# A change to a kernel

A Trainium2 kernel in raw Bass. Each change is traced through the code before it is run; then its result is given, and at the end why.

## The inputs

The reference program's inputs, by name, type and shape:

~~~text
x: float32 [4, 512, 512]
ctx_1024: float32 [4, 512, 256]
L0_attn_w_atten: float32 [1536, 512]
L0_attn_w_proj: float32 [512, 512]
L0_xattn_Wq: float32 [128, 256]
L0_xattn_bq: float32 [128]
L0_xattn_Wk: float32 [128, 256]
L0_xattn_bk: float32 [128]
L0_ffn_W_router: float32 [512, 8]
L0_ffn_We_gate: float32 [8, 512, 352]
L0_ffn_We_up: float32 [8, 512, 352]
L0_ffn_We_down: float32 [8, 352, 512]
L0_ffn_Ws_gate: float32 [512, 704]
L0_ffn_Ws_up: float32 [512, 704]
L0_ffn_Ws_down: float32 [704, 512]
~~~

## The kernel

This version passes the check below. Parts that the changes do not touch are left out, as marked.

~~~python
from contextlib import ExitStack
import numpy as np
import concourse.bass as bass
from concourse import mybir
P = 128
F32 = mybir.dt.float32
F32R = mybir.dt.float32r
I32 = mybir.dt.int32
ALU = mybir.AluOpType
ACT = mybir.ActivationFunctionType
AX_X = mybir.AxisListType.X
BATCHES, TOKENS, DIM = 4, 512, 512
CTX = 256
HEADS, HDIM = 16, 32
EXPERTS, EDIM = 8, 352
SHARED = 2
SLOTS = EXPERTS + SHARED
TT = TOKENS // P
TILES = BATCHES * TT
CC = DIM // P
GROUPS = HEADS * HDIM // P
GH = P // HDIM
STEPS = GROUPS * TT
BT = 256
BA = BT // P
BLOCKS = BATCHES * TOKENS // BT
ROUTED_BLOCKS = 2 * BLOCKS + EXPERTS - 1
SLOT_COLS = (ROUTED_BLOCKS + 1) * BA
GU_SIZE, D_SIZE = SLOTS * 2 * DIM * EDIM, SLOTS * EDIM * DIM
EXP_LAG, DIVIDE_LAG, TURN_LAG, WEIGH_LAG = 1, 2, 3, 4
HCHUNKS = [(f * P, min(P, EDIM - f * P)) for f in range((EDIM + P - 1) // P)]
NF = len(HCHUNKS)
# ... lines 33 to 36 left out
def build(nc, x, ctxT, waT, wpT, wqT, wkT, bq, bk, wr, we, cosT, sinT, out):
    with ExitStack() as stack:
        def sb(name, shape, dt=F32):
            return stack.enter_context(nc.sbuf_tensor(name, shape, dt))
# ... lines 41 to 47 left out
        first_i = sb("first_i", [P, EXPERTS + 1], I32)
        xn3_d = nc.dram_tensor("xn3_d", [BATCHES * TOKENS, DIM], F32).ap()
        token_d = nc.dram_tensor("token_d", [SLOT_COLS * P, 1], I32).ap()
        y_d = nc.dram_tensor("y_d", [(ROUTED_BLOCKS + 1) * BT, DIM], F32).ap()
        attention = stack.enter_context(ExitStack())
        def sb(name, shape, dt=F32):
            return attention.enter_context(nc.sbuf_tensor(name, shape, dt))
# ... lines 55 to 67 stand in the diff
        mx = sb("mx", [P, 2, GH])
        nb = sb("nb", [P, 2, GH])
        sums = sb("sums", [P, 2, GH])
        rsum = sb("rsum", [P, 2, GH])
        ctx_sb = sb("ctx_sb", [P, CTX // P, TOKENS])
        wp_sb = sb("wp_sb", [P, CC, DIM])
# ... lines 74 to 94 left out
        r_sc = sb("r_sc", [P, TT, EXPERTS])
        r_t = sb("r_t", [P, TT, EXPERTS])
        r_m = sb("r_m", [P, TT])
        r_oh = sb("r_oh", [P, TT, EXPERTS])
        attention.close()
        def sb(name, shape, dt=F32):
# ... lines 101 to 110 stand in the diff
        h_lo = sb("h_lo", [P, NF, BT], F32R)
        y_sb = sb("y_sb", [P, BA, DIM])
        class Path:
            def __init__(self, name):
                self.x = sb(name + "_x", [P, BA, DIM])
                self.xT_hi = sb(name + "_xT_hi", [P, CC, BT], F32R)
                self.xT_lo = sb(name + "_xT_lo", [P, CC, BT], F32R)
                self.x_loaded = sem(name + "_x_loaded")
                self.x_turned = sem(name + "_x_turned")
                self.xT_hi_done = sem(name + "_xT_hi_done")
                self.xT_done = sem(name + "_xT_done")
                self.gu_mm = sem(name + "_gu_mm")
                self.sg_done = sem(name + "_sg_done")
                self.h_done = sem(name + "_h_done")
                self.h_hi_done = sem(name + "_h_hi_done")
                self.hT_done = sem(name + "_hT_done")
                self.y_mm = sem(name + "_y_mm")
                self.y_out = sem(name + "_y_out")
        shared = Path("shared")
        picked = sb("picked", [P, 2, 2, DIM])
        pick_i = sb("pick_i", [P, 2, 2], I32)
        tri = sb("tri", [P, P])
        ones = sb("ones", [P, P])
# ... lines 134 to 139 left out
        tots = sb("tots", [P, TILES, EXPERTS])
        before = sb("before", [P, TILES + 1, EXPERTS])
        steps = sb("steps", [P, EXPERTS, BLOCKS - 1])
# ... lines 143 to 145 left out
        first_row = sb("first_row", [P, EXPERTS])
        row = sb("row", [P, TILES, EXPERTS])
        row_k = sb("row_k", [P, 2, TILES])
        place_lo = sb("place_lo", [P, 2, TILES], I32)
        place_hi = sb("place_hi", [P, 2, TILES], I32)
        place_i = sb("place_i", [P, 2, TILES], I32)
        routed = Path("routed")
# ... lines 153 to 158 stand in the diff
        E_MAX, E_EXP, E_DIVIDE, E_TURN, E_COPY = 1, 2, 3, 4, 5
        MIXES = {18: (0,), 19: (1,), 20: (2,), 21: (3,)}
        LN3_TURNS = {24: (0, 1), 26: (2, 3)}
# ... lines 162 to 171 stand in the diff
            group, at = divmod(place, 2 * TT)
            return ((group + 1, QK_PLACES[at]),) if at in QK_PLACES and group + 1 < GROUPS else ()
        x_loaded = sem("x_loaded")
# ... lines 175 to 192 left out
        stacked = sem("stacked")
# ... lines 194 to 203 left out
        proj_mm = sem("proj_mm")
        proj_added = sem("proj_added")
# ... lines 206 to 220 left out
        r_shift = sem("r_shift")
        r_exp = sem("r_exp")
        raw_loaded = sem("raw_loaded")
        hi_made = sem("hi_made")
        lo_made = sem("lo_made")
# ... lines 226 to 228 left out
        count_mm = sem("count_mm")
        d_link = sem("d_link")
# ... lines 231 to 246 left out
        STACK = 2 * 3 * GH * 16
        ROUTER_LINKS = 19
        def weight_chunks(gu, d):
            return ([gu[:, i:i + 2, :] for i in range(0, 2 * CC, 2)] +
                    [d[:, 0:NF - 1, :], d[0:HCHUNKS[-1][1], NF - 1, :]])
        WC = CC + 2
        RAW = 3 * 16
# ... lines 254 to 264 left out
        def _(sp):
            sp.dma_start(acc[:, 0:TT, :], x_v[0]).then_inc(x_loaded, 16)
            def load_context(p):
                sp.wait_ge(aT_done, p * TT)
                sp.dma_start(ctx_sb[:], ctx_v[:, bass.ds(p * NCTX, NCTX), :]).then_inc(ctx_loaded, 16)
            def stack_heads(b, g):
                for i, (stacks, parts) in enumerate(((qs, (rope_b, rope_b, rope_a)), (ks, (rope_b, rope_a, rope_b)))):
                    sp.wait_ge(rope_done, b * (2 * GROUPS) + (2 * g + i + 1))
                    for j, part in enumerate(parts):
                        for h in range(GH):
                            sp.dma_start(stacks[j * HDIM:(j + 1) * HDIM, g % 2, h, :].bitcast(F32),
                                         part[i][h * HDIM:(h + 1) * HDIM, :]).then_inc(stacked, 16)
            def store_xn3(p, ln):
                sp.wait_ge(ln_xn, ln * TT + TT)
                sp.dma_start(xn3_v[:, bass.ds(p * TT, TT), :], xn[:]).then_inc(xn3_stored, 16)
# ... lines 280 to 286 left out
                                 (acc[:, TT:TILES, :], x[TT * P:, :].rearrange("(t p) d -> p t d", p=P))])]
            for loaded, moves in loads:
                if loaded is w_loaded:
# ... lines 290 to 300 stand in the diff
                    stack_heads(b + 1, 0)
            beside(0, None)
            with sp.Fori(1, BATCHES - 1) as b:
                beside(b, b - 1)
# ... lines 305 to 331 stand in the diff
            def store_blocks(e):
                lo, hi = block_range(sp, e)
                with sp.Fori(lo, hi) as j:
                    sp.wait_ge(routed.y_out, j * BA + (BA + 2))
                    sp.dma_start(y_d[bass.ds(j * BT, BT), :].rearrange("(a p) d -> p a d", p=P), y_sb[:])\
                        .then_inc(y_stored, 16)
            with sp.Fori(0, EXPERTS - 1) as e:
# ... lines 339 to 342 left out
            with sp.Fori(total, ROUTED_BLOCKS + 1) as j:
                sp.dma_start(y_d[bass.ds(j * BT, BT), :].rearrange("(a p) d -> p a d", p=P),
                             zero_row[:].unsqueeze(1).to_broadcast([P, BA, DIM])).then_inc(y_stored, 16)
            with sp.Fori(0, BLOCKS) as j:
                sp.wait_ge(shared.x_turned, j * BA + (BLOCKS + 1) * BA)
                load_tokens((j + 1) % BLOCKS)
                sp.wait_ge(tile_done, j + 1)
                sp.dma_start(out_v[:, bass.ds(j * BA, BA), :], acc[:, bass.ds(j * BA, BA), :]).then_inc(stored, 16)
            sp.wait_ge(stored, 16 * BLOCKS)
        @block.gpsimd
        def _(pool):
# ... lines 354 to 376 left out
            pool.wait_ge(r_link, BATCHES * ROUTER_LINKS)
            pool.wait_ge(xn3_stored, 16 * BATCHES + 1)
            nc.gpsimd.memset(table_zero[:], 0).then_inc(consts_b, 1)
            nc.gpsimd.memset(tri[:], 1.0).then_inc(zeroed, 1)
# ... lines 381 to 416 left out
            with pool.Fori(0, BLOCKS) as j:
# ... lines 418 to 420 left out
                nc.gpsimd.tensor_copy(pick_i[:], slot_i[:, :, bass.ds(j * BA, BA)]).then_inc(pick_copied, 1)
# ... lines 422 to 429 left out
        def _(act):
            def copy_turned(dst, ln, tiles):
                for t in tiles:
                    act.wait_ge(ln_tr, ln * TT + t + 1)
                    nc.scalar.copy(dst[:, :, t * P:(t + 1) * P],
                                   ps[:, X_BANK + t % 2, :].rearrange("p (c n) -> p c n", c=CC)).then_inc(ln_xnT, 1)
# ... lines 436 to 442 left out
            def copy_probsT(b, n, h):
# ... lines 444 to 447 left out
                nc.scalar.copy(probsT[n % 2][:, h, 0:w], ps[:, T_BANK + h % 2, 0:w]).then_inc(pT_done, 1)
            def copy_yT(b, n):
                if n % TT == TT - 1:
                    act.wait_ge(pv_mm, b * STEPS + n + 1)
                    nc.scalar.copy(yT[:, n // TT, :], ps[:, O_BANK, :]).then_inc(yT_done, 1)
            def cross(p, ln, place):
                if place == CTX_QK + 1:
                    for i, dst in enumerate((q2, k2)):
                        act.wait_ge(qk2_mm, p * 2 + i + 1)
                        nc.scalar.activation(dst[:], ps[:, X_BANK + i, :], ACT.Identity, bias=bias_sb[:, i:i + 1],
                                             scale=1.0).then_inc(qk2_done, 1)
                copy_turned(xn_xT, ln, LN2_TURNS.get(place - 1, ()))
                for t in ENERGIES.get(place - E_EXP, ()):
                    act.wait_ge(e_nb, p * TT + t + 1)
                    nc.scalar.activation(att[:, t % 2, :], ps[:, X_BANK + t % 2, :], ACT.Exp, bias=a_nb[:, t:t + 1],
                                         scale=1.0, accum_out=a_sums[:, t:t + 1]).then_inc(e_exp, 1)
                for t in ENERGIES.get(place - E_COPY, ()):
                    act.wait_ge(aT_mm, p * TT + t + 1)
                    nc.scalar.copy(attT[:, :, t * P:(t + 1) * P],
                                   ps[:, X_BANK + t % 2, :].rearrange("p (c n) -> p c n", c=TT)).then_inc(aT_done, 1)
                copy_turned(xn_xT, ln + 1, LN3_TURNS.get(place - 1, ()))
# ... lines 469 to 474 stand in the diff
                    nc.scalar.copy(v_sb[:, t, :], ps[:, X_BANK + t % 2, :]).then_inc(v_done, 1)
                for r in range(STEPS + WEIGH_LAG):
                    for h in range(GH):
# ... lines 478 to 481 left out
                        for place in places(r, h):
                            if p is not None:
                                cross(p, b * 3 - 1, place)
# ... lines 485 to 490 stand in the diff
            attend(0, None)
            act.wait_ge(w_loaded, 16 * W_LOADS)
# ... lines 493 to 533 stand in the diff
            with act.Fori(0, EXPERTS // 2) as pair:
                for k in range(2):
                    split(pair * 2 + (k + 2), k)
                    lo, hi = block_range(act, pair * 2 + k)
                    with act.Fori(lo, hi) as j:
                        silu(routed, j)
# ... lines 540 to 542 left out
        def _(pe):
            pe.wait_ge(consts, 3)
            def turn_ln(ln, tiles, free):
                for t in tiles:
# ... lines 547 to 551 left out
                    for c in range(CC):
                        last = nc.tensor.transpose(ps[:, X_BANK + t % 2, c * P:(c + 1) * P], xn[:, t, c * P:(c + 1) * P],
                                                   ident[:])
                    last.then_inc(ln_tr, 1)
            def project_qk(b, g, i):
                e = 2 * g + i
                if not isinstance(b, int) or b or e:
                    pe.wait_ge(qk_used, b * (2 * GROUPS) + e)
                for c in range(CC):
                    col = i * DIM + g * P
                    last = nc.tensor.matmul(ps[:, QK_BANK, :], wa_sb[:, c, col:col + P], xnT[:, c, :],
                                            start=(c == 0), stop=(c == CC - 1))
                last.then_inc(qk_mm, 1)
            def scores(b, n, h):
                g, i = divmod(n, TT)
                w = max((i + 1) * P, 2 * P)
                if h == 0:
                    pe.wait_ge(stacked, b * (GROUPS * STACK) + (g + 1) * STACK)
# ... lines 570 to 574 left out
            def turn_probs(b, n, h):
# ... lines 576 to 578 left out
                for j in range(n % TT + 1):
                    last = nc.tensor.transpose(ps[:, T_BANK + h % 2, j * P:(j + 1) * P],
                                               probs[n % TT][:, h, j * P:(j + 1) * P], ident[:])
                last.then_inc(pT_mm, 1)
            def weigh(b, n, j):
# ... lines 584 to 588 left out
                for h in range(GH):
                    last = nc.tensor.matmul(ps[h * HDIM:(h + 1) * HDIM, O_BANK, i * P:(i + 1) * P],
# ... lines 591 to 595 left out
            def project_out(p, free):
# ... lines 597 to 599 left out
                for t in range(TT):
                    if t >= 2:
                        pe.wait_ge(proj_added, p * TT + t - 1)
                    for c in range(CC):
                        last = nc.tensor.matmul(ps[:, X_BANK + t % 2, :], yT[:, c, t * P:(t + 1) * P], wp_sb[:, c, :],
                                                start=(c == 0), stop=(c == CC - 1))
                    last.then_inc(proj_mm, 1)
            def cross(p, ln, place, free=None):
                if place == CTX_QK:
                    pe.wait_ge(ctx_loaded, p * 16 + 16)
                    pe.wait_ge(free[0], free[1])
                    for i, w in enumerate((wq_sb, wk_sb)):
                        for c in range(NCTX):
                            last = nc.tensor.matmul(ps[:, X_BANK + i, :], w[:, c, :], ctx_sb[:, c, :],
# ... lines 614 to 623 left out
                for t in ENERGIES.get(place - E_TURN, ()):
                    pe.wait_ge(a_ready, p * TT + t + 1)
                    for c in range(TT):
                        last = nc.tensor.transpose(ps[:, X_BANK + t % 2, c * P:(c + 1) * P],
                                                   att[:, t % 2, c * P:(c + 1) * P], ident[:])
                    last.then_inc(aT_mm, 1)
                for t in MIXES.get(place, ()):
# ... lines 631 to 634 left out
                    for c in range(TT):
                        last = nc.tensor.matmul(ps[:, X_BANK + t % 2, :], xn_xT[:, c, t * P:(t + 1) * P], attT[:, c, :],
# ... lines 637 to 639 left out
                if place == ROUTE:
                    pe.wait_ge(ln_xnT, (ln + 1) * TT + TT)
                    for t in range(TT):
                        for c in range(CC):
                            last = nc.tensor.matmul(ps[:, X_BANK, t * EXPERTS:(t + 1) * EXPERTS],
                                                    xn_xT[:, c, t * P:(t + 1) * P], wr_sb[:, c, :],
                                                    start=(c == 0), stop=(c == CC - 1))
                    last.then_inc(r_mm, 1)
            def attend(b, p, last=False):
# ... lines 649 to 652 left out
                for t in range(TT):
                    if t >= 2:
                        pe.wait_ge(v_done, b * TT + t - 1)
                    elif p is not None:
                        pe.wait_ge(proj_added, p * TT + TT - 1 + t)
# ... lines 658 to 690 left out
            attend(0, None)
            pe.wait_ge(w_loaded, 16 * W_LOADS)
            with pe.Fori(1, BATCHES - 1) as b:
# ... lines 694 to 739 stand in the diff
            pe.wait_ge(shared.y_out, (BLOCKS + 1) * BA)
            pe.wait_ge(slots_ready, 1)
            with pe.Fori(0, EXPERTS // 2) as pair:
                for k in range(2):
                    pe.wait_ge(lo_made, pair * (2 * WC) + WC * (k + 2))
# ... lines 745 to 749 left out
            pe.wait_ge(routed.xT_done, total * BA + BA)
            pe.wait_ge(routed.y_out, total * BA + BA)
            pass_wait(pe)
            pe.wait_ge(lo_made, SLOTS * WC)
# ... lines 754 to 756 left out
        def _(dve):
# ... lines 758 to 760 left out
            def normalise(b, ln, stored):
                pass_wait(dve)
                for t in range(TT):
                    nc.vector.bn_stats(stats[:, t, :], acc[:, bass.ds(b * TT + t, 1), :]
                                       .rearrange("p o d -> p (o d)")).then_inc(ln_stats, 1)
                per = 2 * TT
                dve.wait_ge(ln_stats, ln * per + TT)
                pass_wait(dve)
                for t in range(TT):
                    nc.vector.bn_aggr(mv[:, t, :], stats[:, t, :]).then_inc(ln_stats, 1)
                dve.wait_ge(ln_stats, ln * per + per)
                nc.vector.tensor_scalar(veps[:], mv[:, :, 1], EPS, None, ALU.add).then_inc(ln_var, 1)
                if not isinstance(ln, int) or ln:
                    dve.wait_ge(ln_tr, ln * TT)
                if stored is not None:
                    dve.wait_ge(xn3_stored, stored)
                dve.wait_ge(ln_rstd, ln + 1)
                for t in range(TT):
                    nc.vector.tensor_scalar(xn[:, t, :], acc[:, bass.ds(b * TT + t, 1), :]
                                            .rearrange("p o d -> p (o d)"), mv[:, t, 0:1], rstd[:, t:t + 1],
                                            ALU.subtract, ALU.mult).then_inc(ln_xn, 1)
            swap = [i ^ 1 for i in range(32)]
            ROPE_LINKS = 5
            def rope(b, g, i):
                e = 2 * g + i
                if not isinstance(b, int) or b or g:
                    dve.wait_ge(stacked, b * (GROUPS * STACK) + g * STACK)
                links = b * (2 * GROUPS * ROPE_LINKS) + e * ROPE_LINKS
                raw, low, high = ps[:, QK_BANK, :], rope_a[i], rope_b[i]
# ... lines 790 to 823 left out
            def add_to_residual(b, tiles, ready, added):
                for t in tiles:
                    dve.wait_ge(ready, b * TT + t + 1)
                    tile = acc[:, bass.ds(b * TT + t, 1), :].rearrange("p o d -> p (o d)")
                    nc.vector.tensor_tensor(tile, tile, ps[:, X_BANK + t % 2, :], ALU.add).then_inc(added, 1)
                if TT - 1 in tiles:
                    dve.wait_ge(added, b * TT + TT)
            def route(b):
                count = [0]
                def link(ins):
                    count[0] += 1
                    ins.then_inc(r_link, 1)
                    dve.wait_ge(r_link, b * ROUTER_LINKS + count[0])
# ... lines 837 to 841 left out
                nc.vector.tensor_tensor(r_t[:], logits, wide(r_m[:]), ALU.subtract).then_inc(r_shift, 1)
# ... lines 843 to 861 left out
            def cross(p, ln, place):
                for t in ENERGIES.get(place - E_MAX, ()):
                    dve.wait_ge(e_mm, p * TT + t + 1)
                    nc.vector.tensor_reduce(a_mx[:, t:t + 1], ps[:, X_BANK + t % 2, :], AX_X, ALU.max)\
                        .then_inc(e_max, 1)
                    dve.wait_ge(e_max, p * TT + t + 1)
                    nc.vector.tensor_scalar(a_nb[:, t:t + 1], a_mx[:, t:t + 1], -1.0, None, ALU.mult)\
                        .then_inc(e_nb, 1)
                for t in ENERGIES.get(place - E_DIVIDE, ()):
                    dve.wait_ge(e_exp, p * TT + t + 1)
                    nc.vector.reciprocal(a_rsum[:, t:t + 1], a_sums[:, t:t + 1]).then_inc(e_rsum, 1)
                    dve.wait_ge(e_rsum, p * TT + t + 1)
                    nc.vector.tensor_scalar(att[:, t % 2, :], att[:, t % 2, :], a_rsum[:, t:t + 1], None,
                                            ALU.mult).then_inc(a_ready, 1)
                mixed = MIXES.get(place - 1, ())
                add_to_residual(p, mixed, xm_mm, xm_added)
                if TT - 1 in mixed:
# ... lines 879 to 884 stand in the diff
                    normalise(p, b * 3 - 1, None)
                for r in range(STEPS + WEIGH_LAG):
                    for h in range(GH):
# ... lines 888 to 891 left out
                        for place in places(r, h):
                            for g, i in later_group(place - 1):
                                rope(b, g, i)
                            if p is not None:
                                cross(p, b * 3 - 1, place)
                            if place == NEXT_NORM and not last:
                                if p is None:
                                    dve.wait_ge(w_loaded, 16 * W_LOADS)
# ... lines 900 to 905 stand in the diff
                rope(0, 0, i)
            attend(0, None)
# ... lines 908 to 946 stand in the diff
                link(nc.vector.tensor_scalar(nblk[:], nblk[:], 1.0, None, ALU.add))
                for e in range(EXPERTS):
                    link(nc.vector.tensor_tensor(first[:, e + 1:e + 2], first[:, e:e + 1], nblk[:, e:e + 1], ALU.add))
                link(nc.vector.tensor_copy(first_i[:], first[:]))
                link(nc.vector.tensor_scalar(first_row[:], first[:, 0:EXPERTS], float(BT), None, ALU.mult))
                link(nc.vector.tensor_tensor(row[:], within, before[:, 0:TILES, :], ALU.add))
                link(nc.vector.tensor_tensor(row[:], row[:], first_row[:].unsqueeze(1)
                                             .to_broadcast([P, TILES, EXPERTS]), ALU.add))
                for k in range(2):
                    link(nc.vector.tensor_tensor(both[:], onehot[:, k], row[:], ALU.mult))
                    link(nc.vector.tensor_reduce(row_k[:, k, :], both[:], AX_X, ALU.add))
                link(nc.vector.tensor_copy(slot_i[:], row_k[:]))
                link(nc.vector.tensor_scalar(place_lo[:], slot_i[:], P - 1, None, ALU.bitwise_and))
                link(nc.vector.tensor_scalar(place_hi[:], slot_i[:], P.bit_length() - 1, None,
                                             ALU.arith_shift_right))
                nc.vector.scalar_tensor_tensor(out=place_i[:], in0=place_lo[:], scalar=float(SLOT_COLS),
                                               in1=place_hi[:], op0=ALU.mult, op1=ALU.add).then_inc(slots_ready, 1)
            def turn(path, block):
# ... lines 965 to 1000 stand in the diff
                for k in range(2):
                    for i in range(WC):
                        low_part(pair * 2 + (k + 2), k, i)
                    lo, hi = block_range(dve, pair * 2 + k)
                    with dve.Fori(lo, hi) as j:
# ... lines 1006 to 1019 stand in the diff
                    for a in range(BA):
                        if k == 0:
                            dve.wait_ge(pick_loaded[a], j * 32 + 32)
                        tile = tile_of(j, a)
                        nc.vector.scalar_tensor_tensor(
                            out=tile, in0=picked[:, a, k, :], scalar=weight[:, k, bass.ds(j * BA + a, 1)], in1=tile,
                            op0=ALU.mult, op1=ALU.add).then_inc(acc_link, 1)
                    dve.wait_ge(acc_link, j * (2 * BA) + (k + 1) * BA)
# ... lines 1028 to 1066 left out
~~~

## The check

Each version is built for the chip and then run in the instruction-level simulator with its race detector on. The run must end, and the outputs must be finite and agree with the reference within bounds. A version can fail by a data race, a semaphore race, a deadlock, NaN or inf, wrong values, a read of memory that it has not written, or a refusal by the build. The simulator fills memory that was never written with NaN and refuses most reads of bytes that still belong to an earlier tile. The race detector takes semaphore waits and drains, with what follows from them, as order. Queue order serves between TensorE's matmuls and transposes, except in the row-tile case below; on another engine it does not order a compute instruction's write after an earlier compute instruction's read, whatever the distance. It also counts as data races, when nothing orders them, two engines on one PSUM bank and 32-partition quadrant, reads included; two matmuls from different row tiles of one tiling mode into one bank and quadrant; and two Pool instructions in which different Q7 cores both read or both write the same 16 partitions, the cores being counted from each operand's start partition. A wait on an engine's compute instruction covers its earlier compute instructions. Most reads of SBUF or PSUM bytes last written under another tensor's name are refused, padding included.

## Change 1, to the kernel above

~~~diff
--- before.py
+++ after.py
@@ -55,13 +55,15 @@
         wa_sb = sb("wa_sb", [P, CC, 3 * DIM])
         cos_sb = sb("cos_sb", [P, TOKENS])
         sin_sb = sb("sin_sb", [P, TOKENS])
+        xnT = sb("xnT", [P, CC, TOKENS])
+        rope_a = [sb(f"rope_a{i}", [P, TOKENS]) for i in range(2)]
+        rope_b = [sb(f"rope_b{i}", [P, TOKENS]) for i in range(2)]
+        room = 3 * (2 * CC * EDIM + NF * DIM) - (CC * 3 * DIM + 2 * TOKENS + CC * TOKENS + 4 * TOKENS)
+        sb("spare", [P, room])
         mask = sb("mask", [P, TOKENS])
-        xnT = sb("xnT", [P, CC, TOKENS])
         v_sb = sb("v_sb", [P, TT, DIM])
         qs = sb("qs", [3 * HDIM, 2, GH, TOKENS], F32R)
         ks = sb("ks", [3 * HDIM, 2, GH, TOKENS], F32R)
-        rope_a = [sb(f"rope_a{i}", [P, TOKENS]) for i in range(2)]
-        rope_b = [sb(f"rope_b{i}", [P, TOKENS]) for i in range(2)]
         assert WEIGH_LAG == TT
         probs = [sb(f"probs{i}", [P, GH, (i + 1) * P]) for i in range(TT)]
         probsT = [sb(f"probsT{i}", [P, GH, (TT - 1 + i) * P]) for i in range(2)]
@@ -101,10 +103,12 @@
             return stack.enter_context(nc.sbuf_tensor(name, shape, dt))
         gu_raw = sb("gu_raw", [P, 2 * CC, EDIM])
         d_raw = sb("d_raw", [P, NF, DIM])
-        gu_hi = [sb(f"gu_hi{k}", [P, 2 * CC, EDIM], F32R) for k in range(2)]
-        gu_lo = [sb(f"gu_lo{k}", [P, 2 * CC, EDIM], F32R) for k in range(2)]
-        d_hi = [sb(f"d_hi{k}", [P, NF, DIM], F32R) for k in range(2)]
-        d_lo = [sb(f"d_lo{k}", [P, NF, DIM], F32R) for k in range(2)]
+        gu_hi, d_hi, gu_lo, d_lo = [], [], [], []
+        for k in range(2):
+            gu_hi.append(sb(f"gu_hi{k}", [P, 2 * CC, EDIM], F32R))
+            d_hi.append(sb(f"d_hi{k}", [P, NF, DIM], F32R))
+            gu_lo.append(sb(f"gu_lo{k}", [P, 2 * CC, EDIM], F32R))
+            d_lo.append(sb(f"d_lo{k}", [P, NF, DIM], F32R))
         sg = sb("sg", [P, NF, BT])
         hf = sb("hf", [P, NF, BT])
         h_hi = sb("h_hi", [P, NF, BT], F32R)
@@ -153,6 +157,7 @@
         shared.loads, routed.loads = 1, BA
         ps = stack.enter_context(nc.psum_tensor("ps", [P, 8, 512], F32))
         S_BANK, T_BANK, O_BANK, QK_BANK, X_BANK = 0, 2, 4, 5, 6
+        XT_BANK, Y_BANK, COUNT_BANK = 3, 5, 7
         CTX_QK = 0
         LN2_TURNS = {2: (0, 1), 4: (2, 3)}
         ENERGIES = {6: (0, 1), 12: (2, 3)}
@@ -162,10 +167,21 @@
         ROUTE = 28
         CROSS_PLACES = ROUTE + 2
         NEXT_NORM = 27
-        SPLIT_PLACES = (7, 10, 13, 15, 17, 19)
         NEXT_TURNS = {31: (0, 1), 33: (2, 3)}
         NEXT_QK = {35: 0, 37: 1}
+        SPLIT_PLACES = (28, 30, 32, 34, 36, 38)
+        EARLY_BLOCKS, EARLY_PERIOD = 4, 7
+        EARLY_GU = {1: 0, 2: 1, 3: 2}
+        EARLY_TURN = 4
+        EARLY_Y = {7: 0, 8: 1}
+        EARLY_PLACES = (EARLY_BLOCKS - 1) * EARLY_PERIOD + 10
         QK_PLACES = {0: 0, 2: 1}
+        def early(place, steps):
+            for j in range(EARLY_BLOCKS):
+                if place - j * EARLY_PERIOD in steps:
+                    yield j, steps[place - j * EARLY_PERIOD]
+        def later(steps, by):
+            return {place + by: value for place, value in steps.items()}
         def places(step, head):
             return (2 * step + head // 2,) if head % 2 == 1 else ()
         def later_group(place):
@@ -290,11 +306,23 @@
                     stack_heads(0, 0)
                 for dst, src in moves:
                     sp.dma_start(dst, src).then_inc(loaded, 16)
+            gu_v = we[0:GU_SIZE].rearrange("(r p n) -> p r n", p=P, n=EDIM)
+            d_v = we[GU_SIZE:GU_SIZE + D_SIZE].rearrange("(r n) -> r n", n=DIM)
+            def load_weights(s):
+                if not isinstance(s, int) or s:
+                    sp.wait_ge(lo_made, s * WC)
+                f0, fn = HCHUNKS[-1]
+                sp.dma_start(gu_raw[:], gu_v[:, bass.ds(s * (2 * CC), 2 * CC), :]).then_inc(raw_loaded, 16)
+                sp.dma_start(d_raw[:, 0:NF - 1, :], d_v[bass.ds(s * EDIM, (NF - 1) * P), :]
+                             .rearrange("(f p) n -> p f n", p=P)).then_inc(raw_loaded, 16)
+                sp.dma_start(d_raw[0:fn, NF - 1, :], d_v[bass.ds(s * EDIM + f0, fn), :]).then_inc(raw_loaded, 16)
             def beside(b, p, last=False):
                 if p is not None:
                     load_context(p)
                 for g in range(1, GROUPS):
                     stack_heads(b, g)
+                if last:
+                    load_weights(0)
                 if p is not None:
                     store_xn3(p, b * 3)
                 if not last:
@@ -305,27 +333,22 @@
             beside(BATCHES - 1, BATCHES - 2, last=True)
             def load_tokens(block):
                 sp.dma_start(shared.x[:], xn3_v[:, bass.ds(block * BA, BA), :]).then_inc(shared.x_loaded, 16)
-            gu_v = we[0:GU_SIZE].rearrange("(r p n) -> p r n", p=P, n=EDIM)
-            d_v = we[GU_SIZE:GU_SIZE + D_SIZE].rearrange("(r n) -> r n", n=DIM)
-            def load_weights(s):
-                if not isinstance(s, int) or s:
-                    sp.wait_ge(lo_made, s * WC)
-                f0, fn = HCHUNKS[-1]
-                sp.dma_start(gu_raw[:], gu_v[:, bass.ds(s * (2 * CC), 2 * CC), :]).then_inc(raw_loaded, 16)
-                sp.dma_start(d_raw[:, 0:NF - 1, :], d_v[bass.ds(s * EDIM, (NF - 1) * P), :]
-                             .rearrange("(f p) n -> p f n", p=P)).then_inc(raw_loaded, 16)
-                sp.dma_start(d_raw[0:fn, NF - 1, :], d_v[bass.ds(s * EDIM + f0, fn), :]).then_inc(raw_loaded, 16)
             load_context(BATCHES - 1)
             sp.wait_ge(yT_done, BATCHES * GROUPS)
-            load_weights(0)
             load_tokens(0)
+            load_weights(1)
+            for j in range(EARLY_BLOCKS):
+                sp.wait_ge(shared.x_turned, j * BA + BA)
+                load_tokens(j + 1)
             store_xn3(BATCHES - 1, BATCHES * 3 - 1)
-            load_weights(1)
             sp.wait_ge(consts_b, 6)
             sp.dma_start(token_d.rearrange("(p n) o -> p (n o)", p=P), table_zero[:]).then_inc(table_cleared, 16)
             sp.wait_ge(xn3_stored, 16 * BATCHES + 1)
+            for j in range(EARLY_BLOCKS, EARLY_BLOCKS + 2):
+                sp.wait_ge(shared.x_turned, j * BA + BA)
+                load_tokens(j + 1)
             load_weights(2)
-            with sp.Fori(0, BLOCKS) as j:
+            with sp.Fori(EARLY_BLOCKS + 2, BLOCKS) as j:
                 sp.wait_ge(shared.x_turned, j * BA + BA)
                 load_tokens((j + 1) % BLOCKS)
             sp.wait_ge(slots_ready, 1)
@@ -469,6 +492,9 @@
                 if place == ROUTE + 1:
                     act.wait_ge(r_shift, p + 1)
                     nc.scalar.activation(r_sc[:], r_t[:], ACT.Exp).then_inc(r_exp, 1)
+            def high_part(n, buf, i):
+                src, dst = weight_chunks(gu_raw, d_raw)[i], weight_chunks(gu_hi[buf], d_hi[buf])[i]
+                nc.scalar.copy(dst, src).then_inc(hi_made, 1)
             def attend(b, p, last=False):
                 for t in range(TT):
                     act.wait_ge(v_mm, b * TT + t + 1)
@@ -485,6 +511,11 @@
                             if place - 1 in NEXT_TURNS and not last:
                                 act.wait_ge(qk_mm, b * (2 * GROUPS) + 2 * GROUPS)
                                 copy_turned(xnT, b * 3 + 1, NEXT_TURNS[place - 1])
+                            if place in SPLIT_PLACES and last:
+                                if place == SPLIT_PLACES[0]:
+                                    act.wait_ge(raw_loaded, RAW)
+                                    act.wait_ge(stacked, BATCHES * GROUPS * STACK)
+                                high_part(0, 0, SPLIT_PLACES.index(place))
                     if 0 <= r - WEIGH_LAG < STEPS:
                         copy_yT(b, r - WEIGH_LAG)
             copy_turned(xnT, 0, range(TT))
@@ -493,41 +524,46 @@
             with act.Fori(1, BATCHES - 1) as b:
                 attend(b, b - 1)
             attend(BATCHES - 1, BATCHES - 2, last=True)
-            def high_part(n, buf, i):
-                src, dst = weight_chunks(gu_raw, d_raw)[i], weight_chunks(gu_hi[buf], d_hi[buf])[i]
-                nc.scalar.copy(dst, src).then_inc(hi_made, 1)
             def split(n, buf):
                 act.wait_ge(slot_done, n - 1)
                 act.wait_ge(raw_loaded, n * RAW + RAW)
                 for i in range(WC):
                     high_part(n, buf, i)
-            for place in range(CROSS_PLACES):
-                cross(BATCHES - 1, 3 * BATCHES - 2, place)
-                if place in SPLIT_PLACES:
-                    if place == SPLIT_PLACES[0]:
-                        act.wait_ge(raw_loaded, RAW)
-                    high_part(0, 0, SPLIT_PLACES.index(place))
             def turn(path, block):
                 for a in range(BA):
                     act.wait_ge(path.x_turned, block * BA + a + 1)
                     nc.scalar.copy(path.xT_hi[:, :, a * P:(a + 1) * P],
-                                   ps[:, 3 + a, :].rearrange("p (c n) -> p c n", c=CC)).then_inc(path.xT_hi_done, 1)
+                                   ps[:, XT_BANK + a, :].rearrange("p (c n) -> p c n", c=CC)).then_inc(path.xT_hi_done, 1)
+            def silu_chunk(path, j, f):
+                fn = HCHUNKS[f][1]
+                act.wait_ge(path.gu_mm, j * NF + f + 1)
+                nc.scalar.activation(sg[0:fn, f, :], ps[0:fn, f, 0:BT], ACT.Silu).then_inc(path.sg_done, 1)
+            def hidden_high(path, j, f):
+                fn = HCHUNKS[f][1]
+                act.wait_ge(path.h_done, j * NF + NF + f + 1)
+                nc.scalar.copy(h_hi[0:fn, f, :], hf[0:fn, f, :]).then_inc(path.h_hi_done, 1)
             def silu(path, j):
                 for f in range(NF + 1):
                     if f < NF:
-                        fn = HCHUNKS[f][1]
-                        act.wait_ge(path.gu_mm, j * NF + f + 1)
-                        nc.scalar.activation(sg[0:fn, f, :], ps[0:fn, f, 0:BT], ACT.Silu).then_inc(path.sg_done, 1)
+                        silu_chunk(path, j, f)
                     if f >= 1:
-                        fn = HCHUNKS[f - 1][1]
-                        act.wait_ge(path.h_done, j * NF + NF + f)
-                        nc.scalar.copy(h_hi[0:fn, f - 1, :], hf[0:fn, f - 1, :]).then_inc(path.h_hi_done, 1)
+                        hidden_high(path, j, f - 1)
                 turn(path, j + 1)
             turn(shared, 0)
+            for place in range(EARLY_PLACES):
+                cross(BATCHES - 1, 3 * BATCHES - 2, place)
+                for j, f in early(place, later(EARLY_GU, 1)):
+                    silu_chunk(shared, j, f)
+                for j, f in early(place, later(EARLY_GU, 2)):
+                    hidden_high(shared, j, f)
+                for j, _ in early(place, {EARLY_TURN + 1: 0}):
+                    turn(shared, j + 1)
+            for j in range(EARLY_BLOCKS, EARLY_BLOCKS + 2):
+                silu(shared, j)
             act.wait_ge(raw_loaded, 2 * RAW)
             for i in range(WC):
                 high_part(1, 1, i)
-            with act.Fori(0, BLOCKS) as j:
+            with act.Fori(EARLY_BLOCKS + 2, BLOCKS) as j:
                 silu(shared, j)
             turn(routed, 0)
             act.wait_ge(slots_ready, 1)
@@ -694,46 +730,65 @@
                 attend(b, b - 1)
             attend(BATCHES - 1, BATCHES - 2, last=True)
             project_out(BATCHES - 1, [(r_shift, BATCHES - 1), (ln_xnT, (3 * BATCHES - 3) * TT + TT)])
-            for place in range(CROSS_PLACES):
-                cross(BATCHES - 1, 3 * BATCHES - 2, place, (proj_added, BATCHES * TT))
-            pe.wait_ge(r_shift, BATCHES)
             def turn(path, block):
                 pe.wait_ge(path.x_loaded, block * (16 * path.loads) + 16 * path.loads)
                 for a in range(BA):
                     for c in range(CC):
-                        last = nc.tensor.transpose(ps[:, 3 + a, c * P:(c + 1) * P], path.x[:, a, c * P:(c + 1) * P],
+                        last = nc.tensor.transpose(ps[:, XT_BANK + a, c * P:(c + 1) * P], path.x[:, a, c * P:(c + 1) * P],
                                                    ident[:])
                     last.then_inc(path.x_turned, 1)
+            def gate_up(path, j, buf, f):
+                f0, fn = HCHUNKS[f]
+                pe.wait_ge(path.h_done, j * NF + f + 1)
+                for m in range(2):
+                    terms = [(w, xT, m * CC + c, c) for w, xT in ((gu_hi[buf], path.xT_hi), (gu_lo[buf], path.xT_hi),
+                                                                  (gu_hi[buf], path.xT_lo)) for c in range(CC)]
+                    for i, (w, xT, r, c) in enumerate(terms):
+                        last = nc.tensor.matmul(ps[0:fn, f, m * BT:(m + 1) * BT], w[:, r, f0:f0 + fn], xT[:, c, :],
+                                                start=(i == 0), stop=(i == len(terms) - 1))
+                last.then_inc(path.gu_mm, 1)
+            def down(buf, f, a, bank):
+                fn = HCHUNKS[f][1]
+                for i, (h, w) in enumerate(((h_hi, d_hi[buf]), (h_hi, d_lo[buf]), (h_lo, d_hi[buf]))):
+                    last = nc.tensor.matmul(ps[:, bank, :], h[0:fn, f, a * P:(a + 1) * P], w[0:fn, f, :],
+                                            start=(f == 0 and i == 0), stop=(f == NF - 1 and i == 2),
+                                            skip_group_check=True)
+                return last
             def expert(path, j, buf):
                 pe.wait_ge(path.xT_done, j * BA + BA)
-                for f, (f0, fn) in enumerate(HCHUNKS):
-                    pe.wait_ge(path.h_done, j * NF + f + 1)
-                    for m in range(2):
-                        terms = [(w, xT, m * CC + c, c) for w, xT in ((gu_hi[buf], path.xT_hi), (gu_lo[buf], path.xT_hi),
-                                                                      (gu_hi[buf], path.xT_lo)) for c in range(CC)]
-                        for i, (w, xT, r, c) in enumerate(terms):
-                            last = nc.tensor.matmul(ps[0:fn, f, m * BT:(m + 1) * BT], w[:, r, f0:f0 + fn], xT[:, c, :],
-                                                    start=(i == 0), stop=(i == len(terms) - 1))
-                    last.then_inc(path.gu_mm, 1)
+                for f in range(NF):
+                    gate_up(path, j, buf, f)
                 turn(path, j + 1)
                 pe.wait_ge(path.y_out, j * BA + BA)
-                for f, (f0, fn) in enumerate(HCHUNKS):
+                for f in range(NF):
                     pe.wait_ge(path.hT_done, j * NF + f + 1)
                     for a in range(BA):
-                        for i, (h, w) in enumerate(((h_hi, d_hi[buf]), (h_hi, d_lo[buf]), (h_lo, d_hi[buf]))):
-                            last = nc.tensor.matmul(ps[:, 5 + a, :], h[0:fn, f, a * P:(a + 1) * P], w[0:fn, f, :],
-                                                    start=(f == 0 and i == 0), stop=(f == NF - 1 and i == 2),
-                                                    skip_group_check=True)
+                        last = down(buf, f, a, Y_BANK + a)
                         if f == NF - 1:
                             last.then_inc(path.y_mm, 1)
+            turn(shared, 0)
+            for place in range(EARLY_PLACES):
+                cross(BATCHES - 1, 3 * BATCHES - 2, place, (proj_added, BATCHES * TT))
+                for j, f in early(place, EARLY_GU):
+                    if f == 0:
+                        pe.wait_ge(lo_made, WC)
+                        pe.wait_ge(shared.xT_done, j * BA + BA)
+                    gate_up(shared, j, 0, f)
+                for j, _ in early(place, {EARLY_TURN: 0}):
+                    turn(shared, j + 1)
+                for j, a in early(place, EARLY_Y):
+                    pe.wait_ge(shared.hT_done, j * NF + NF)
+                    pe.wait_ge(shared.y_out, j * BA + (BA + a))
+                    for f in range(NF):
+                        last = down(0, f, a, Y_BANK)
+                    last.then_inc(shared.y_mm, 1)
+            pe.wait_ge(r_shift, BATCHES)
             pe.wait_ge(consts_b, 6)
-            turn(shared, 0)
             pe.wait_ge(both_done, 1)
             flat = both[:].rearrange("p t e -> p (t e)")
-            nc.tensor.matmul(ps[:, 7, 0:P], tri[:], flat, start=True, stop=True)
-            nc.tensor.matmul(ps[:, 7, P:2 * P], ones[:], flat, start=True, stop=True).then_inc(count_mm, 1)
-            pe.wait_ge(lo_made, WC)
-            with pe.Fori(0, BLOCKS) as j:
+            nc.tensor.matmul(ps[:, COUNT_BANK, 0:P], tri[:], flat, start=True, stop=True)
+            nc.tensor.matmul(ps[:, COUNT_BANK, P:2 * P], ones[:], flat, start=True, stop=True).then_inc(count_mm, 1)
+            with pe.Fori(EARLY_BLOCKS, BLOCKS) as j:
                 expert(shared, j, 0)
             pe.wait_ge(shared.xT_done, (BLOCKS + 1) * BA)
             turn(routed, 0)
@@ -879,6 +934,11 @@
                     normalise(p, ln + 1, None)
                 if place == ROUTE + 1:
                     route(p)
+            def low_part(n, buf, i):
+                dve.wait_ge(hi_made, n * WC + (i + 1))
+                src, high, dst = (weight_chunks(gu, d)[i] for gu, d in
+                                  ((gu_raw, d_raw), (gu_hi[buf], d_hi[buf]), (gu_lo[buf], d_lo[buf])))
+                nc.vector.tensor_tensor(dst, src, high.bitcast(F32), ALU.subtract).then_inc(lo_made, 1)
             def attend(b, p, last=False):
                 if p is not None:
                     add_to_residual(p, range(TT), proj_mm, proj_added)
@@ -900,6 +960,8 @@
                                 normalise(b + 1, b * 3 + 1, None if p is None else b * 16 + 1)
                             if place - 1 in NEXT_QK and not last:
                                 rope(b + 1, 0, NEXT_QK[place - 1])
+                            if place in SPLIT_PLACES and last:
+                                low_part(0, 0, SPLIT_PLACES.index(place))
             normalise(0, 0, None)
             dve.wait_ge(tables_loaded, 32)
             for i in range(2):
@@ -908,39 +970,31 @@
             with dve.Fori(1, BATCHES - 1) as b:
                 attend(b, b - 1)
             attend(BATCHES - 1, BATCHES - 2, last=True)
-            add_to_residual(BATCHES - 1, range(TT), proj_mm, proj_added)
-            normalise(BATCHES - 1, 3 * BATCHES - 2, 16 * (BATCHES - 1) + 1)
-            def low_part(n, buf, i):
-                dve.wait_ge(hi_made, n * WC + (i + 1))
-                src, high, dst = (weight_chunks(gu, d)[i] for gu, d in
-                                  ((gu_raw, d_raw), (gu_hi[buf], d_hi[buf]), (gu_lo[buf], d_lo[buf])))
-                nc.vector.tensor_tensor(dst, src, high.bitcast(F32), ALU.subtract).then_inc(lo_made, 1)
-            for place in range(CROSS_PLACES):
-                cross(BATCHES - 1, 3 * BATCHES - 2, place)
-                if place - 1 in SPLIT_PLACES:
-                    low_part(0, 0, SPLIT_PLACES.index(place - 1))
             for k in range(2):
                 dve.nop().then_inc(picked_used[k], 1)
             for path in (shared, routed):
                 dve.nop().then_inc(path.h_done, NF)
                 dve.nop().then_inc(path.y_out, BA)
             dve.nop().then_inc(y_stored, 16)
-            def dispatch():
-                count = [0]
-                def link(ins):
-                    count[0] += 1
-                    ins.then_inc(d_link, 1)
-                    dve.wait_ge(d_link, count[0])
+            add_to_residual(BATCHES - 1, range(TT), proj_mm, proj_added)
+            normalise(BATCHES - 1, 3 * BATCHES - 2, 16 * (BATCHES - 1) + 1)
+            count = [0]
+            def link(ins):
+                count[0] += 1
+                ins.then_inc(d_link, 1)
+                dve.wait_ge(d_link, count[0])
+            within = ps[:, COUNT_BANK, 0:P].rearrange("p (t e) -> p t e", e=EXPERTS)
+            def count_tokens():
                 dve.wait_ge(xn3_stored, 16 * BATCHES + 1)
                 nc.vector.tensor_tensor(both[:], onehot[:, 0], onehot[:, 1], ALU.add).then_inc(both_done, 1)
                 link(nc.vector.memset(before[:, 0, :], 0.0))
                 link(nc.vector.memset(first[:, 0:1], 0.0))
                 dve.wait_ge(count_mm, 1)
                 dve.wait_ge(consts_b, 6)
-                within = ps[:, 7, 0:P].rearrange("p (t e) -> p t e", e=EXPERTS)
-                link(nc.vector.tensor_copy(tots[:], ps[:, 7, P:2 * P].rearrange("p (t e) -> p t e", e=EXPERTS)))
+                link(nc.vector.tensor_copy(tots[:], ps[:, COUNT_BANK, P:2 * P].rearrange("p (t e) -> p t e", e=EXPERTS)))
                 for t in range(TILES):
                     link(nc.vector.tensor_tensor(before[:, t + 1, :], before[:, t, :], tots[:, t, :], ALU.add))
+            def place_experts():
                 link(nc.vector.tensor_tensor(more[:], before[:, TILES, :].unsqueeze(2)
                                              .to_broadcast([P, EXPERTS, BLOCKS - 1]), steps[:], ALU.is_gt))
                 link(nc.vector.tensor_reduce(nblk[:], more[:], AX_X, ALU.add))
@@ -965,36 +1019,56 @@
                 for a in range(BA):
                     dve.wait_ge(path.xT_hi_done, block * BA + a + 1)
                     cols = slice(a * P, (a + 1) * P)
-                    nc.vector.tensor_tensor(path.xT_lo[:, :, cols], ps[:, 3 + a, :].rearrange("p (c n) -> p c n", c=CC),
+                    nc.vector.tensor_tensor(path.xT_lo[:, :, cols], ps[:, XT_BANK + a, :].rearrange("p (c n) -> p c n", c=CC),
                                             path.xT_hi[:, :, cols].bitcast(F32), ALU.subtract).then_inc(path.xT_done, 1)
+            def gate_by_up(path, j, f):
+                fn = HCHUNKS[f][1]
+                dve.wait_ge(path.sg_done, j * NF + f + 1)
+                nc.vector.tensor_tensor(hf[0:fn, f, :], sg[0:fn, f, :], ps[0:fn, f, BT:2 * BT], ALU.mult)\
+                    .then_inc(path.h_done, 1)
+            def hidden_low(path, j, f):
+                fn = HCHUNKS[f][1]
+                dve.wait_ge(path.h_hi_done, j * NF + f + 1)
+                nc.vector.tensor_tensor(h_lo[0:fn, f, :], hf[0:fn, f, :], h_hi[0:fn, f, :].bitcast(F32),
+                                        ALU.subtract).then_inc(path.hT_done, 1)
             def expert(path, j, put):
                 for f in range(NF + 1):
                     if f < NF:
-                        fn = HCHUNKS[f][1]
-                        dve.wait_ge(path.sg_done, j * NF + f + 1)
-                        nc.vector.tensor_tensor(hf[0:fn, f, :], sg[0:fn, f, :], ps[0:fn, f, BT:2 * BT], ALU.mult)\
-                            .then_inc(path.h_done, 1)
+                        gate_by_up(path, j, f)
                     if f >= 1:
-                        fn = HCHUNKS[f - 1][1]
-                        dve.wait_ge(path.h_hi_done, j * NF + f)
-                        nc.vector.tensor_tensor(h_lo[0:fn, f - 1, :], hf[0:fn, f - 1, :],
-                                                h_hi[0:fn, f - 1, :].bitcast(F32), ALU.subtract)\
-                            .then_inc(path.hT_done, 1)
+                        hidden_low(path, j, f - 1)
                 turn(path, j + 1)
                 for a in range(BA):
                     dve.wait_ge(path.y_mm, j * BA + a + 1)
                     put(a)
             def tile_of(j, a):
                 return acc[:, bass.ds(j * BA + a, 1), :].rearrange("p o d -> p (o d)")
+            def adder(j, bank):
+                def add(a):
+                    tile = tile_of(j, a)
+                    nc.vector.tensor_tensor(tile, tile, ps[:, bank(a), :], ALU.add).then_inc(shared.y_out, 1)
+                return add
             turn(shared, 0)
-            dispatch()
+            for place in range(EARLY_PLACES):
+                for j, a in early(place, later(EARLY_Y, 1)):
+                    dve.wait_ge(shared.y_mm, j * BA + a + 1)
+                    adder(j, lambda a: Y_BANK)(a)
+                cross(BATCHES - 1, 3 * BATCHES - 2, place)
+                for j, f in early(place, later(EARLY_GU, 1)):
+                    gate_by_up(shared, j, f)
+                for j, f in early(place, later(EARLY_GU, 2)):
+                    hidden_low(shared, j, f)
+                for j, _ in early(place, {EARLY_TURN + 1: 0}):
+                    turn(shared, j + 1)
+            count_tokens()
+            j = EARLY_BLOCKS
+            expert(shared, j, adder(j, lambda a: Y_BANK + a))
+            place_experts()
+            expert(shared, j + 1, adder(j + 1, lambda a: Y_BANK + a))
             for i in range(WC):
                 low_part(1, 1, i)
-            with dve.Fori(0, BLOCKS) as j:
-                def add(a):
-                    tile = tile_of(j, a)
-                    nc.vector.tensor_tensor(tile, tile, ps[:, 5 + a, :], ALU.add).then_inc(shared.y_out, 1)
-                expert(shared, j, add)
+            with dve.Fori(EARLY_BLOCKS + 2, BLOCKS) as j:
+                expert(shared, j, adder(j, lambda a: Y_BANK + a))
             dve.nop().then_inc(slot_done, 1)
             turn(routed, 0)
             with dve.Fori(0, EXPERTS // 2) as pair:
@@ -1006,14 +1080,14 @@
                         def store(a):
                             if a == 0:
                                 dve.wait_ge(y_stored, j * 16 + 16)
-                            nc.vector.tensor_copy(y_sb[:, a, :], ps[:, 5 + a, :]).then_inc(routed.y_out, 1)
+                            nc.vector.tensor_copy(y_sb[:, a, :], ps[:, Y_BANK + a, :]).then_inc(routed.y_out, 1)
                         expert(routed, j, store)
                     dve.nop().then_inc(slot_done, 1)
             dve.wait_ge(shared.y_out, (BLOCKS + 1) * BA)
             with dve.Fori(0, BLOCKS) as j:
                 def add(a):
                     tile = tile_of(j, a)
-                    nc.vector.tensor_tensor(tile, tile, ps[:, 5 + a, :], ALU.add).then_inc(shared.y_out, 1)
+                    nc.vector.tensor_tensor(tile, tile, ps[:, Y_BANK + a, :], ALU.add).then_inc(shared.y_out, 1)
                 expert(shared, j + BLOCKS, add)
                 dve.wait_ge(shared.y_out, j * BA + (BLOCKS + 2) * BA)
                 for k in range(2):
~~~

### Trace

1. Hunks in order.
 - Attention scope: `xnT`, `rope_a`, `rope_b` move forward, and `spare` of `room` floats is added.
 - Expert scope: each weight set becomes hi, d_hi, lo, d_lo in turn.
 - Constants: XT_BANK 3, Y_BANK 5, COUNT_BANK 7, SPLIT_PLACES 28..38, EARLY_* tables.
 - SP: `load_weights(0)` goes inside the last `beside`. Token blocks 0 to 4 load before `store_xn3(3)`.
 - ACT: `high_part(0)` inside the last `attend`, then early silu, hidden and turn steps.
 - PE: `gate_up` and `down` are split out, and blocks 0..3 run between cross places with Y in bank 5.
 - DVE: `low_part(0)` inside `attend`, nops earlier, `dispatch` split around block 4, early adds.

2. Layout, in floats per partition from the common base. Attention: wa_sb 0-6144, cos -6656, sin -7168, xnT -9216, ropes -11264. `room` = 3*(2816+1536) - 11264 = 1792, so `mask` starts at 13056. Experts: gu_raw 0-2816, d_raw -4352, gu_hi0 -7168, d_hi0 -8704, gu_lo0 -11520, d_lo0 -13056. Set 0 therefore ends exactly where `mask` begins.

3. Does the extra 7168 bytes fit? Named tensors (acc 8192, xn, xn_xT, yT and attT at 2048 each, and the rest) give about 54.7k floats, near 219 KB, if none share storage. The same sum for the passing code, with onehot, router tiles and weights added, already exceeds 208 KiB. So the sum rests on an unseen declaration or limit. Lines 41-47 and 74-94 are left out, so the total cannot be formed; this stays open as a risk.

4. May `load_weights(0)` overwrite wa_sb? It follows `stack_heads(3,3)`, which waits `rope_done` 3*8+8 = 32. The last rope has consumed the last `qk_mm`, and the V projections precede it on PE. The raw bytes 0-4352 lie inside wa_sb only. Closed.

5. May `high_part(0)` write 4352-8704 (wa, cos, sin, xnT)? At place 28 ACT waits `raw_loaded` 48 (three DMAs) and `stacked` 4*4*384 = 6144. Every stacking DMA has landed, and each waited on its rope, so cos, sin and xnT reads are ordered. `low_part` covers xnT and the ropes, and waits `hi_made`, inheriting the same order. Stacking for group 3 comes from ropes at places 17 and 19, before 28.

6. Can the same-place wait deadlock? DVE at place 28 waits for ACT at place 28, whose route exponent comes only at 29 and needs DVE at 29. The attention parts use lags 1, 2, 3 and 4; lines 478-481 and 888-891 are left out, but the printed lag constants put ACT's inputs from DVE at earlier steps. No printed cycle.

7. Which live tensors do the early blocks overlap? Set 1 is 13056-21760. sg through h_lo are 21760-24832, y_sb ends at 25856, and shared x, xT_hi and xT_lo are 25856-28928. In attention, mask, v, qs, ks and probs occupy 13056-28928 (probs 23808-28928). So shared ends exactly at probsT, clear of ctx_sb (32544) and the cross buffers. SP waits `yT_done` 16 before `load_tokens(0)`. That needs the last `pv_mm`, after all PE reads of probs, qs, ks and v.

8. Do the early token loads see stored rows? The Trainium skill's DMA page says one queue does not order two DMAs, so a completion wait is needed. Blocks 0-3 are batches 0 and 1. DVE waited `xn3_stored` 33 in attend(2), and SP follows by `yT_done`. Block 4 is batch 2: SP waits `x_turned` 8, made by PE at place 2*7+4 = 18. By then PE has waited on LN2, and DVE waited 16*3+1 = 49 before writing `xn`. Store 2 has landed. Blocks 5 and 6 load after the wait for 65. Closed.

9. Transpose banks. `turn(shared,0)` writes banks 3 and 4, last T_BANK+1 and O_BANK. It waits `x_loaded` 16, issued after `yT_done` 16, so ACT's reads are past. `turn(j+1)` at place 7j+4 overwrites banks and later xT_hi. PE waited `xT_done` j*2+2 at place 7j+1, and the three gate_up calls precede it on PE. ACT writes xT_hi after `x_turned`, and DVE writes xT_lo after `xT_hi_done`.

10. Gate banks 0..2, trip j=0: nops set `h_done` to 3, so waits 1, 2, 3 pass. The nops are now early, and the Trainium skill's PSUM page warns that a nop's increment is no completion signal. Does PE rely on it for old S or T bank reads? No: `shared.xT_done` 2 comes from real DVE instructions after all of those. Trip j=1 waits 4, 5, 6, which are gate_by_up(0,f), and these follow silu's read of the same bank. Trip j=3 waits 10, 11, 12.

11. Hidden buffers at the overlap. At place 8 PE issues gate_up(1,0) before down(0,a=1), which still reads h_hi and h_lo. Could `gu_mm` release hidden_high(1,0) too soon? ACT waits `h_done` 7, from gate_by_up(1,0) at DVE place 9. DVE at place 9 first runs `dve.wait_ge(shared.y_mm, j * BA + a + 1)` with value 2, so h_hi is safe. The same wait orders the DVE rewrite of hf after its own hidden_low read, through `hT_done` 3 on PE. sg is released by PE's `h_done` 4 before the new `gu_mm`.

12. Bank 5 serves both tiles. PE waits `y_out` 2, then 3, then 4 for (1,0), so each prior DVE add is complete. Cross uses 6 and 7, so no early overlap. Last trip j=3: Y at places 28 and 29, DVE adds at 29 and 30, and EARLY_PLACES = 31 covers them. The final wait is 9. Block 4 waits `y_out` 10 = 2+8.

13. Cycle check at the tail. PE 28: ROUTE, then down a=0. DVE 29: add, then route. ACT 29 waits `r_shift` 4. PE 29 waits the add. No loop.

14. Bank 7 for counts: PE waited `ln_xnT` at ROUTE and then `both_done`, so its readers are past. `within` is read by `place_experts` after block 4 has begun, and expert writes banks 0..6 only, so it survives. Bank 6 for block 4 is free by `both_done`.

15. SP tail: load(5) waits `x_turned` 10, load(6) waits 12 from expert(4). `load_weights(2)` waits `lo_made` 12, which needs only blocks 4 and 5 and turn(6). Block 6 is already requested, so there is no cycle. The loop 6..7 loads 7 and 0. ACT, PE and DVE all run blocks 0-3, 4, 5, 6-7 with matching counts.

16. Adds into acc for blocks 0..3 touch batches 0 and 1, while cross works on batch 3. Their earlier residual writes were followed by `dve.wait_ge(added, ...)`. Operands keep the engines and dtypes they had.

17. Weighing: the riskiest new access is hidden_high(1,0) over h_hi that down(0,1) reads, and the y_mm wait of step 11 closes it. The remaining doubts are the 7 KiB of unseen space and the hidden attention lines. The forecast is that this version passes.

Verdict before the run: it passes the check (chance of passing: 81 in 100).

### Result

The version passed the check.

## Why change 1 passed

A near version failed with a data race:

~~~text
RaceCondition: Single-core race (core 0)
WRITE(h_hi) without proper synchronization with prior op READ(h_hi) which is PE instruction #2289, but this WRITE is only synchronized with PE instructions through #2287.
Prior Instruction I-5293 :  PE Matmult out=[dt.float32@ps_set+2560:[[4096, 128], [1, 512]]] in=[dt.float32r@d_lo0_set:[[1536, 128], [1, 512]], dt.float32r@h_hi_set+128:[[768, 128], [1, 128]]] start_tensor_calc=False stop_tensor_calc=False tile_size=(128, 128) tile_position=(0, 0) 
Current Instruction I-2096 : ACT TensorCopy wait:S[shared_h_done]>=7 out=[dt.float32r@h_hi_set:[[768, 128], [1, 256]]] in=[dt.float32@hf_set:[[768, 128], [1, 256]]]  update:S[shared_h_hi_done]++1
~~~

From that version to this one:

~~~diff
--- before.py
+++ after.py
@@ -174,6 +174,6 @@
         EARLY_GU = {1: 0, 2: 1, 3: 2}
         EARLY_TURN = 4
-        EARLY_Y = {7: 0, 9: 1}
-        EARLY_PLACES = (EARLY_BLOCKS - 1) * EARLY_PERIOD + 11
+        EARLY_Y = {7: 0, 8: 1}
+        EARLY_PLACES = (EARLY_BLOCKS - 1) * EARLY_PERIOD + 10
         QK_PLACES = {0: 0, 2: 1}
         def early(place, steps):
@@ -345,6 +345,9 @@
             sp.dma_start(token_d.rearrange("(p n) o -> p (n o)", p=P), table_zero[:]).then_inc(table_cleared, 16)
             sp.wait_ge(xn3_stored, 16 * BATCHES + 1)
+            for j in range(EARLY_BLOCKS, EARLY_BLOCKS + 2):
+                sp.wait_ge(shared.x_turned, j * BA + BA)
+                load_tokens(j + 1)
             load_weights(2)
-            with sp.Fori(EARLY_BLOCKS, BLOCKS) as j:
+            with sp.Fori(EARLY_BLOCKS + 2, BLOCKS) as j:
                 sp.wait_ge(shared.x_turned, j * BA + BA)
                 load_tokens((j + 1) % BLOCKS)
~~~

The weakest place is `h_hi` where block 1 overlaps the second half of block 0. PE runs `gate_up(1,0)` and then `down(0, f, 1, Y_BANK)` at place 8, and ACT's `hidden_high(1,0)` rewrites `h_hi` at place 10 on `h_done` 7 (3 by nop, 3 from block 0, 1 from block 1).

`EARLY_Y = {7: 0, 8: 1}` protects it. DVE at place 9 runs `dve.wait_ge(shared.y_mm, j * BA + a + 1)` with value 2 before `gate_by_up(1,0)` raises `h_done` to 7. ACT's own `silu_chunk(1,1)` at place 10 also waits `gu_mm` 5, from PE place 9, after that `down`.

With `{7: 0, 9: 1}` the `down` follows `gate_up(1,1)` on PE and the `y_mm` wait moves to DVE place 10, so neither wait covers it. The message names that pair: `h_hi_set+128` (a=1) with `d_lo0_set` into `ps_set+2560` (bank 5), against ACT's write after `shared_h_done]>=7`. Coverage through #2287 likely ends at `gate_up(1,1)`.

The rule comes from the check: a wait on an engine's compute instruction covers its earlier compute instructions, and not its later ones.

The near version's loads also formed a cycle: `load_weights(2)` waited `lo_made` 12 before block 5 was requested, while DVE needed block 5 first (not run).

On a chip. No chip run of this version is shown, and a pass in the simulator leaves that open.

The trace in hindsight. The forecast was right. Step 11 decided it, naming the exact pair and the `y_mm` wait of 2. It left out a second cover, ACT's `gu_mm` 5 wait. Step 15 closed the load cycle with `x_turned` 10 and 12 and `lo_made` 12; these recount.

The layout recounts: `room` 1792, `mask` at 13056, shared ending at 28928, `ctx_sb` at 32544.

Step 3's "near 219 KB" and its claim on the passing code are guesses over left-out declarations; the build settles that the space fits. Step 6 rested on left-out lines for ACT and DVE, and step 4's `qk_mm` and projection order too; the pass settles both for the simulator.

To carry over. When blocks are software-pipelined through single buffers such as `h_hi`, find the last reader of the old block in PE's order and check that a wait leading to the next write names that reader, a later PE compute instruction or an explicit PE drain behind it. When loads share one queue with a blocking weight load, check that every block needed before that wait can pass is already requested.
